# A change to a kernel

A Trainium2 kernel in raw Bass. Each change is traced through the code before it is run; then its result is given, and at the end why.

## The inputs

From the reference program:

~~~python
kernel_name = 'mk_gnn_ffn_d1_gnn_r8_e6a30b'
~~~

The reference program's inputs, by name, type and shape:

~~~text
x: float32 [6250, 256]
src: int32 [200000]
dst: int32 [200000]
L0_gnn_W: float32 [256, 256]
L0_gnn_b: float32 [256]
L0_ffn_W_gat: float32 [256, 16]
L0_ffn_att_src: float32 [4, 4]
L0_ffn_att_dst: float32 [4, 4]
L0_ffn_b_gat: float32 [16]
L0_ffn_ln_gamma: float32 [16]
L0_ffn_ln_beta: float32 [16]
L0_ffn_W1: float32 [4, 256, 512]
L0_ffn_b1: float32 [4, 512]
L0_ffn_W2: float32 [4, 512, 256]
L0_ffn_b2: float32 [4, 256]
L0_ffn_edge_index: int32 [2, 131072]
~~~

## The kernel

This version passes the check below. Parts that the changes do not touch are left out, as marked.

~~~python
import concourse.bass as bass
from concourse import mybir
from concourse.alu_op_type import AluOpType as ALU
from contextlib import ExitStack
F32 = mybir.dt.float32
BF16 = mybir.dt.bfloat16
I32 = mybir.dt.int32
ACT = mybir.ActivationFunctionType
AX = mybir.AxisListType
P = 128
KEY_BIAS = 0x10000000
FIELD = 0x1FFF
# ... lines 13 to 56 left out
PLANS = {"first": sort_plan(FIRST_W, True), "second": sort_plan(SECOND_W, True), "route": sort_plan(ROUTE_W, False)}
WIDTHS = {"first": FIRST_W, "second": SECOND_W, "route": ROUTE_W}
TURNS = {net: [s for s in PLANS[net][0] if s[0] == "turn"] for net in PLANS}
def gnn_ffn_kernel(nc, x, src, dst, gnn_W, gnn_b, W_gat, att_src, att_dst, b_gat, ln_gamma, ln_beta,
# ... lines 61 to 64 left out
    EXP, _, HID = W1.shape
    HEADS = att_src.shape[0]
    FEAT = HEADS * EXP
    ROW = FEAT + 2 * HEADS
    DX = D + ROW
    WX = DX + ROW
    NX = DX + 6
    KC = D // P
    FC = HID // P
    NB = -(-N // P)
    NBP = NB + 1
    TAIL = N - (NB - 1) * P
    CHUNKS = 2
    RAW_W = (500, 1101)
    MORE = 64
    C_E = (P * RAW_W[0], P * 1024 + MORE * (RAW_W[1] - 1024))
    C_COUNTED = (C_E[0], P * RAW_W[1])
    C_W = (FIRST_W, SECOND_W)
    assert sum(C_E) == E1
    WIN = 2
# ... lines 85 to 90 left out
    C_WINS = [-(-e // G) for e in C_E]
    C_STEPS = [w + NB - 1 for w in C_WINS]
    WIN_FROM, STEP_FROM = (0, C_WINS[0]), (0, C_STEPS[0])
    WINS, STEPS = sum(C_WINS), sum(C_STEPS)
    halves = lambda n: [(0, n)] if n <= 300 else [(0, n // 2), (n // 2, n)]
    STEP_PARTS = [halves(n) for n in C_STEPS]
# ... lines 97 to 101 left out
    HQ = 10
    DIGITS_FROM, DIGITS_END = 64, 24
    ROUTE_MARKS = 98
    MARKS = NB
    GG = EXP - 1
    CHT = 4
    NCH = NB // CHT
    REST = NB - NCH * CHT
    GW = -(-(E2 + P * MARKS) // (P * GG * NCH))
    HCOLS = E2_W
    TG = (E2 + P * MARKS) // P
    LAST_W = TG - GW * (GG * NCH - 1)
# ... lines 114 to 119 stand in the diff
    ctx = ExitStack()
    with ctx:
        dram = lambda n, s, d=F32: nc.dram_tensor(n, s, d, kind="Internal").ap()
        brow_d = dram("brow_d", (3, WX), BF16)
        keys2_d = dram("keys2_d", (P * ROUTE_W,), I32)
        h_d = dram("h_d", (NBP * P, DX))
        xT_d = dram("xT_d", (P, NBP, KC * P))
        tab_d = dram("tab_d", (P * NBP, ROW))
        y_d = dram("y_d", (NB * P, EXP, D))
        sums_d = dram("sums_d", (P * TG, ROW))
        def sb(name, shape, dt=F32):
            return ctx.enter_context(nc.sbuf_tensor(name, shape, dt))
        def sem(name):
            return ctx.enter_context(nc.semaphore(name))
        BLOCKS = {net: -(-WIDTHS[net] // P) for net in WIDTHS}
        T_W = {net: BLOCKS[net] * P for net in WIDTHS}
        SORT_AREA = max(2 * T_W["route"] + 2 * E2_W + FIRST_W * 2 + 2 * RAW_W[1] + C_STEPS[1] + 2 * HCOLS + STEPS, 11460)
        big = sb("big", [P, NBP * NX + SORT_AREA])
        nodes = big[:, 0:NBP * NX]
        nodes3 = nodes.rearrange("p (n c) -> p n c", c=NX)
        node_stats = nodes3[:, :, DX:NX]
        o = NBP * NX
# ... lines 142 to 148 left out
        edge_rows = big[:, raw_at:raw_at + 2 * FIRST_W + 2 * RAW_W[1]]
        ROWS_AT = (0, 2 * FIRST_W)
        rows_raw, cols_raw = [], []
        for c in range(CHUNKS):
            rows_raw.append(big[:, o:o + RAW_W[c]].bitcast(I32))
            cols_raw.append(big[:, o + (FIRST_W, RAW_W[1])[c]:o + (FIRST_W, RAW_W[1])[c] + RAW_W[c]].bitcast(I32))
            o += 2 * (FIRST_W, RAW_W[1])[c]
        tile_rows = [edge_rows[:, ROWS_AT[c]:ROWS_AT[c] + C_W[c]] for c in range(CHUNKS)]
        tile_cols = [edge_rows[:, ROWS_AT[c] + (FIRST_W, RAW_W[1])[c]:ROWS_AT[c] + (FIRST_W, RAW_W[1])[c] + C_W[c]].bitcast(I32)
                     for c in range(CHUNKS)]
        block_over = big[:, o:o + C_STEPS[1]]
        o += C_STEPS[1]
# ... lines 161 to 164 left out
        assert o <= NBP * NX + SORT_AREA
        area = [NBP * NX]
        def over(*shape):
            size = 1
            for d in shape:
# ... lines 170 to 172 left out
            if len(shape) == 1:
                return columns
            if len(shape) == 2:
                return columns.rearrange("p (a b) -> p a b", a=shape[0])
            return columns.rearrange("p (a b c) -> p a b c", a=shape[0], b=shape[1])
        edge_ring = over(GG, GW, ROW)
        head_row = over(ROW)
        gat_slot = over(GG, GW).bitcast(I32)
        b_first, b_in, b_reset = over(GW), over(GW), over(GW)
        e_blk = over(GW, HEADS)
        m_run = over(GW + 1, HEADS)
        expo = over(GW, 2 * HEADS)
        keep = over(GW, HEADS)
# ... lines 186 to 193 left out
        nsum = over(NB, ROW)
# ... lines 195 to 199 left out
        assert area[0] <= NBP * NX + SORT_AREA
        gathered = sb("gathered", [P, RING, WIN, DX])
        flat = gathered[:, :, :, :].rearrange("p r t c -> p (r t c)")
# ... lines 203 to 211 stand in the diff
        wraw = flat[:, 8 * D + 4 * DX:10 * D + 4 * DX].rearrange("p (k c) -> p k c", k=KC)
        wt = flat[:, 10 * D + 4 * DX:10 * D + 4 * DX + KC * WX].rearrange("p (k c) -> p k c", k=KC)
# ... lines 214 to 217 left out
        ident = sb("ident", [P, P])
        iota_c = sb("iota_c", [P, P])
# ... lines 220 to 222 left out
        bits = sb("bits", [P, 1], I32)
        sign = sb("sign", [P, 1])
# ... lines 225 to 232 stand in the diff
        ring_tab = late[32:33, 0:STEPS].bitcast(I32)
        node_tab = late[64:65, 0:STEPS].bitcast(I32)
# ... lines 235 to 237 left out
        assert 2 * STEPS + LAY_MAX <= CHT * KC * P + NBP * ROW
        xc = late[:, 0:CHT * KC * P].rearrange("p (n c) -> p n c", n=CHT)
        table = late[:, CHT * KC * P:].rearrange("p (n f) -> p n f", f=ROW)
# ... lines 241 to 247 left out
        IDX_W = GW * GG * NCH
        flags = sb("flags", [P, IDX_W + 2 * (TG + 1)])
        edge_idx = flags[:, 0:IDX_W].bitcast(I32)
# ... lines 251 to 256 stand in the diff
        brow = mid[0:1, 1216:1216 + 2 * WX].rearrange("p (a c) -> p a c", a=2)
        brow_parts = late[0:1, 0:3 * WX // 2].bitcast(BF16).rearrange("p (a c) -> p a c", a=3)
# ... lines 259 to 261 left out
        wg = sb("wg", [P, KC, ROW])
# ... lines 263 to 270 left out
        tails_t = step_iota[0:NS, 0:4 * P].rearrange("p (a c) -> p a c", a=4)
# ... lines 272 to 275 left out
        SPILL_PARTS = [(a, min(a + BANK_NODES, NB), at) for a, at in zip(range(0, NB, BANK_NODES), (6, 7, 0))]
        head_node = sb("head_node", [P, 2])
        head_i = sb("head_i", [P, 3], I32)
        ps = ctx.enter_context(nc.psum_tensor("ps", [P, 8 * 512], F32))
        bank = lambda b: ps[:, b * 512:(b + 1) * 512]
        h_banks = [ps[:, b * 512:(b + 2) * 512].rearrange("p (t c) -> p t c", t=2) for b in (2, 6)]
        ps_step = [bank(2 + j)[:, 0:DX] for j in range(PRING)]
# ... lines 283 to 288 stand in the diff
                S[name] = sem(name)
            return S[name]
        raw_in, w_in, w2_in = [s("raw_in0"), s("raw_in1")], s("w_in"), s("w2_in")
# ... lines 292 to 313 left out
        xn2_ready, xn2_turned, xT2_ready = s("xn2_ready"), s("xn2_turned"), s("xT2_ready")
        xT_stored = [s("xT_stored0"), s("xT_stored1")]
        wg_ready, wg_summed = s("wg_ready"), s("wg_summed")
# ... lines 317 to 322 stand in the diff
        head_in, block_steps, block_expo, block_exp, block_summed = (
            s("head_in"), s("block_steps"), s("block_expo"), s("block_exp"), s("block_summed"))
        block_stored = [s(f"block_stored{g}") for g in range(GG)]
# ... lines 326 to 353 left out
        UNITS = NBP // 2
# ... lines 355 to 368 left out
        stat_tiles = lambda gap: range(min(STAT_FIRST + STAT_TILES * gap, NBP), min(STAT_FIRST + STAT_TILES * (gap + 1), NBP))
        NORM_PARTS = X_PARTS
        VAR_GAP = {-(-(NORM_PARTS[m + 1] - STAT_FIRST) // STAT_TILES): m for m in (1, 2)}
        COST = {"low": 1.37, "high": 1.35, "flip": 0.5, "lay": 1.2, "tiles": 5.0, "keys": 4.0, "save": 0.3, "flags": 9.0}
        def place(entries, first, last):
            total = sum(COST.get(entry[0], 0.7) for _, entry in entries)
            where, at, spent = [], first, 0.0
            for net, entry in entries:
                at = max(at, first + int((last - first - 8) * spent / total))
# ... lines 378 to 401 left out
        for at, net, entry in SIDE:
# ... lines 403 to 412 left out
        def upper_halves(net, which):
# ... lines 414 to 416 left out
            rest = max(width - whole - d, 0)
# ... lines 418 to 433 left out
        def _(sp):
# ... lines 435 to 445 left out
            for q, a in enumerate((att_src, att_dst)):
                sp.dma_start(att[:, q, :], a.rearrange("(o h) e -> o (h e)", o=1).to_broadcast([P, FEAT])).then_inc(wg_in, 16)
# ... lines 448 to 451 left out
            for raw, edges in ((rows_raw[1], src), (cols_raw[1], dst)):
                split = C_E[0] + P * 1024
                sp.dma_start(raw[:, 0:1024], edges[C_E[0]:split].rearrange("(p t) -> p t", p=P)).then_inc(raw_in[1], 16)
                sp.dma_start(raw[0:MORE, 1024:RAW_W[1]], edges[split:E1].rearrange("(p t) -> p t", p=MORE)).then_inc(raw_in[1], 16)
# ... lines 456 to 458 left out
            for q, a in enumerate((b_gat, ln_gamma, ln_beta)):
                sp.dma_start(gpar[:, q, :], a.rearrange("(o f) -> o f", o=1).to_broadcast([P, FEAT])).then_inc(w2_in, 16)
# ... lines 461 to 478 left out
            def note_window(i, j):
                sp.wait_ge(rows_in[j], 32 * i + 32)
                sp.sem_inc(landed, 1)
            def free_window(w):
                steps = sp.value_load(free_tab[0:1, bass.ds(w, 1)], min_val=1, max_val=STEPS)
                sp.wait_ge(step_done, steps)
                sp.sem_inc(slot_free, 1)
# ... lines 486 to 509 left out
            sp.dma_start(tab_d.rearrange("(p n) f -> p n f", p=P), table[:, :, :]).then_inc(table_stored, 16)
            def store_xT(u, par):
                sp.wait_ge(xT2_ready, u + 1)
                sp.dma_start(xT_d[:, bass.ds(2 * u, 2), :], xT[:, par, :].rearrange("p (t c) -> p t c", t=2)).then_inc(xT_stored[par], 16)
# ... lines 514 to 519 left out
            def load_chunk(start, tiles):
                sp.dma_start(xc[:, 0:tiles, :], xT_d[:, bass.ds(start, tiles), :]).then_inc(xc_in, 16)
            def expert_outputs(i, start, tiles, next_start, blocks):
                for e in range(EXP):
                    if e == EXP - 1 and next_start is not None:
                        sp.wait_ge(up_done, (i + 1) * EXP * FC)
                        load_chunk(next_start, CHT)
                    sp.wait_ge(y_copied, EXP * i + e + 1)
                    sp.dma_start(y_d[bass.ds(start * P, tiles * P), e, :].rearrange("(n p) c -> p n c", p=P),
                                 yst[:, e % 2, 0:tiles, :]).then_inc(y_stored[e % 2], 16)
                    if blocks and e < GG:
                        k = (i - 1) * GG + e
                        width = LAST_W if next_start is None and e == GG - 1 else GW
                        sp.wait_ge(block_summed, k + 1)
                        sp.dma_start(sums_d.rearrange("(p t) f -> p t f", p=P)[:, bass.ds(k * GW, width), :],
                                     edge_ring[:, e, 0:width, :]).then_inc(block_stored[e], 16)
            load_chunk(NCH * CHT, REST)
            expert_outputs(0, NCH * CHT, REST, 0, False)
            with sp.Fori(1, NCH) as i:
                expert_outputs(i, (i - 1) * CHT, CHT, i * CHT, True)
            expert_outputs(NCH, (NCH - 1) * CHT, CHT, None, True)
            for e in range(2):
                sp.wait_ge(y_stored[e], 16 * (NCH + 1) * EXP // 2)
            def load_final(q, j):
                sp.dma_start(fin_slot[j].rearrange("p t e c -> p t (e c)"),
                             y_d[bass.ds(q * 2 * P, 2 * P), :, :].rearrange("(t p) e c -> p t (e c)", p=P)).then_inc(fin_in[j], 16)
# ... lines 546 to 560 left out
        def _(pool):
            nc.gpsimd.memset(nodes[:, (NB - 1) * NX:NBP * NX], 0.0).then_inc(consts, 1)
            nc.gpsimd.memset(ident[:, :], 0.0).then_inc(consts, 1)
            nc.gpsimd.memset(tri[:, :], 1.0).then_inc(consts, 1)
            pool.wait_ge(consts, 3)
            nc.gpsimd.affine_select(out=ident[:, :], in_=ident[:, :], compare_op=ALU.not_equal, fill=1.0, base=0,
                                    pattern=[[-1, P]], channel_multiplier=1).then_inc(consts, 1)
            nc.gpsimd.affine_select(out=tri[:, :], in_=tri[:, :], compare_op=ALU.is_ge, fill=0.0, base=0,
                                    pattern=[[1, P]], channel_multiplier=-1).then_inc(consts, 1)
            nc.gpsimd.memset(ones[:, :], 1.0).then_inc(consts, 1)
            nc.gpsimd.memset(zero_bf[:, :], 0.0).then_inc(consts, 1)
            nc.gpsimd.iota(iota_i[:, :], [[0, 1]], base=0, channel_multiplier=1).then_inc(consts, 1)
            nc.gpsimd.iota(iota_c[:, :], [[1, P]], base=0, channel_multiplier=0,
# ... lines 574 to 580 stand in the diff
                           allow_small_or_imprecise_dtypes=True).then_inc(consts, 1)
            nc.gpsimd.memset(ones_bf[:, :], 1.0).then_inc(consts, 1)
            def normalise(u):
# ... lines 584 to 606 left out
            for c in range(CHUNKS):
                pool.wait_ge(tiles_ready, c + 1)
                for w in range(C_WINS[c]):
# ... lines 610 to 612 left out
                    for t in range(WIN):
                        at = WIN * w + t
                        nc.gpsimd.indirect_dma_start(
                            gathered[:, n % RING, t, :], None, h_d[:, :],
                            bass.IndirectOffsetOnAxis(ap=tile_cols[c][:, at:at + 1], axis=0)).then_inc(rows_in[n % RING], 16)
            pool.wait_ge(table_stored, 16)
            pool.wait_ge(slot_ready, 1)
            nc.gpsimd.indirect_dma_start(
                head_row, None, tab_d[:, :], bass.IndirectOffsetOnAxis(ap=head_i[:, 0:1], axis=0)).then_inc(head_in, 16)
            def gather_block(i, g, width, first):
                pool.wait_ge(slot_ready, GG * i + g + 2)
                if not first:
                    pool.wait_ge(block_stored[g], 16 * i)
                pool.sem_inc(gathers_begun, 1)
                for q in range(width):
                    nc.gpsimd.indirect_dma_start(
# ... lines 629 to 640 stand in the diff
            for m in range(2):
                for n in range(NODE_PARTS[m], NODE_PARTS[m + 1]):
                    nc.gpsimd.indirect_dma_start(
                        nsum[:, n, :], None, sums_d[:, :],
                        bass.IndirectOffsetOnAxis(ap=end_idx[:, n:n + 1], axis=0)).then_inc(node_sums_in[m], 16)
        @block.scalar
        def _(act):
            turns_done = [0]
            def turn_copies(net, cur, way):
# ... lines 650 to 652 left out
                if net == "first":
                    nc.scalar.activation(to[:, 0:256], bank(0)[:, 0:256], ACT.Copy).then_inc(turn_copied, 1)
                    return
                nc.scalar.activation(to[:, 0:512], bank(0), ACT.Copy)
                act.wait_ge(turned, 2 * turns_done[0])
                nc.scalar.activation(to[:, 512:1024], bank(1), ACT.Copy)
                left = WIDTHS[net] - 1024
                if way == "F":
                    nc.scalar.activation(to[:, 1024:1024 + left], bank(7)[:, 0:left], ACT.Copy).then_inc(turn_copied, 1)
                else:
                    nc.scalar.activation(to[0:left, 1024:1152], bank(7)[0:left, 0:P], ACT.Copy).then_inc(turn_copied, 1)
            steps_seen = [0]
            def shade(net, turned_before, which):
# ... lines 666 to 670 left out
                for to, frm in upper_halves(net, which):
                    last = nc.scalar.activation(to, frm, ACT.Copy)
                last.then_inc(shaded, 1)
            def count_signs(q):
                c, b = divmod(q, NBP)
                if q == 0 or q == NBP:
# ... lines 677 to 680 left out
                nc.scalar.activation(junk[:, 0:RAW_W[c]], rows_raw[c], ACT.Sign, bias=thr[:, b:b + 1],
# ... lines 682 to 686 left out
            def copy_xT(u):
# ... lines 688 to 690 left out
                nc.scalar.activation(xT[:, u % 2, :], bank(4 + u % 2), ACT.Copy).then_inc(xT_ready, 1)
            def copy_h(u):
# ... lines 693 to 697 left out
                nc.scalar.activation(hst[:, par, :, :], h_banks[par][:, :, 0:DX], ACT.Copy).then_inc(h_copied, 1)
# ... lines 699 to 709 left out
            nc.scalar.activation(wt[:, :, DX:WX], wg[:, :, :], ACT.Copy).then_inc(wt_copied, 1)
# ... lines 711 to 736 left out
            def rows_of_step(k):
# ... lines 738 to 741 left out
                if starts_load(k):
                    n = load_count(k)
                    rows_at[:] = nc.values_load_multi_w_load_instructions(
                        row_tab[0:1, k:k + n], engines=(mybir.EngineType.Activation,), min_val=0, max_val=ROWS_AT[1] + C_W[1] - WIN,
                        skip_runtime_bounds_check_because="the table holds clamped columns")[1]
                nc.scalar.activation(step_rows[:, k % ROWS_RING, :], edge_rows[:, bass.ds(rows_at[k - load_start(k)], WIN)], ACT.Copy).then_inc(rows_ready, 1)
            def digit(q):
                if q >= HQ:
                    act.wait_ge(digit_done, q + 1 - HQ)
                nc.scalar.activation(oh_hi[:, q % HQ, :], digit_axis[:, 0:64], ACT.Sign, bias=dig_hi[:, q:q + 1])
                nc.scalar.activation(oh_lo[:, q % HQ, :], digit_axis[:, :], ACT.Sign, bias=dig_lo[:, q:q + 1]).then_inc(digit_ready, 1)
# ... lines 753 to 758 left out
            for k in range(STEPS):
# ... lines 760 to 770 left out
                if RING <= k < RING + NBP:
                    count_signs(NBP + k - RING)
            act.wait_ge(var_ready, 1)
            nc.scalar.activation(std[:, :], mv[:, :, 1], ACT.Sqrt).then_inc(std_ready, 1)
            def copy_xT2(u, par, first):
# ... lines 776 to 778 left out
                nc.scalar.activation(xT[:, par, :], bank(4 + par), ACT.Copy).then_inc(xT2_ready, 1)
            for par in range(2):
                copy_xT2(par, par, True)
            with act.Fori(1, UNITS // 2) as i:
# ... lines 783 to 789 stand in the diff
                        if not (first and e < 2):
# ... lines 791 to 796 stand in the diff
                    nc.scalar.activation(yst[:, e % 2, 0:tiles, :].rearrange("p n c -> p (n c)"),
                                         ps[:, 1024:1024 + tiles * D], ACT.Copy).then_inc(y_copied, 1)
                    if blocks and e < GG:
# ... lines 800 to 807 stand in the diff
                part = slice(NODE_PARTS[m], NODE_PARTS[m + 1])
                act.wait_ge(share_expo, m + 1)
                nc.scalar.activation(shares[:, :, part, :], shares[:, :, part, :], ACT.Exp).then_inc(share_exp, 1)
# ... lines 811 to 815 left out
                for k in (range(EARLY_TILES), range(EARLY_TILES, len(PE_TILES)))[m]:
                    if k >= DIAGS:
                        act.wait_ge(fin_mul, k - DIAGS + 1)
                    for e in range(EXP):
                        last = nc.scalar.activation(diags[:, k % DIAGS, e, :], ident[:, :], ACT.Copy, scale=gate[:, e, PE_TILES[k]:PE_TILES[k] + 1])
                    last.then_inc(diag_ready, 1)
        @block.tensor
        def _(pe):
            pe.wait_ge(consts, 4)
            pe.wait_ge(w_in, 48)
            for k in range(KC):
                for m in range(KC):
                    last = nc.tensor.transpose(bank(7)[:, (k * KC + m) * P:(k * KC + m + 1) * P],
                                               wraw[:, m, k * P:(k + 1) * P], ident[:, :])
# ... lines 830 to 832 left out
            for m in range(KC):
                last = nc.tensor.matmul(bank(6)[:, 0:ROW], ones[:, :], wg[:, m, :], start=(m == 0), stop=(m == KC - 1))
            last.then_inc(wg_summed, 1)
            pe.wait_ge(wg_ready, 2)
            for k in range(KC):
                for m in range(KC):
                    nc.tensor.matmul(bank(6)[:, k * ROW:(k + 1) * ROW], wraw[:, m, k * P:(k + 1) * P], wg[:, m, :],
                                     start=(m == 0), stop=(m == KC - 1))
            for m in range(KC):
                last = nc.tensor.matmul(bank(6)[0:1, KC * ROW:(KC + 1) * ROW], bcol[:, m:m + 1], wg[:, m, :], start=(m == 0), stop=(m == KC - 1))
            last.then_inc(wt_turned, 1)
            pe.wait_ge(wt_copied, 1)
            def turn_x(u, par, ready, turned_x, first, until):
# ... lines 846 to 848 left out
                for t in range(2 * KC):
                    last = nc.tensor.transpose(bank(4 + par)[:, t * P:(t + 1) * P], xn[:, par, t * P:(t + 1) * P], ident[:, :])
                last.then_inc(turned_x, 1)
            def multiply_h(u, par, first):
# ... lines 853 to 855 left out
                for t in range(2):
                    o = h_banks[par][:, t, 0:WX]
                    for k in range(KC):
                        at = (t * KC + k) * P
# ... lines 860 to 863 left out
            def turn(net, cur, way, lay=None):
# ... lines 865 to 869 left out
                width, blocks = WIDTHS[net], BLOCKS[net]
                order = [0, 1, 2, 3] if net == "first" else [0, 1, 2, 3, 8, 4, 5, 6, 7]
                first = 2 if net == "first" else 4
                for n, b in enumerate(order):
# ... lines 874 to 876 left out
                    rows = min(P, width - b * P)
# ... lines 878 to 883 left out
            def lay_steps(c, n):
# ... lines 885 to 892 left out
                if stage == 0:
                    pe.wait_ge(sums_ready, (c + 1) * NBP)
                    nc.tensor.matmul(tab[0:NB, 0:1], signsum[:, c, 0:NB], ones[:, 0:1], start=True, stop=True)
                    nc.tensor.matmul(tab[0:NB, 1:2], signsum[:, c, 1:NBP], ones[:, 0:1], start=True, stop=True).then_inc(count_done, 1)
# ... lines 897 to 919 left out
            def step(k):
# ... lines 921 to 928 left out
                for t in range(WIN):
                    last = nc.tensor.matmul(ps_step[k % PRING], onehot[:, k % RING, t, :], flat[:, bass.ds(slot + t * DX, DX)],
                                            start=(t == 0), stop=(t == WIN - 1))
                last.then_inc(step_done, 1)
            def digit(q):
                pe.wait_ge(digit_ready, q + 1)
                nc.tensor.matmul(ps_hist, oh_lo[:, q % HQ, :], oh_hi[:, q % HQ, :], start=False, stop=False).then_inc(digit_done, 1)
# ... lines 936 to 949 left out
            turn_x(1, 1, xn2_ready, xn2_turned, True, None)
            with pe.Fori(1, UNITS // 2) as i:
# ... lines 952 to 958 stand in the diff
                    for f in range(FC):
                        if not (first and e == 0 and f < 2):
                            pe.wait_ge(act_done, (i * EXP + e) * FC + f - 1)
                        for k in range(KC):
# ... lines 963 to 968 stand in the diff
                    for n in range(tiles):
                        y = ps[:, 1024 + n * D:1024 + (n + 1) * D]
                        for f in range(FC):
# ... lines 972 to 980 stand in the diff
            last.then_inc(tails_turned, 1)
            pe.wait_ge(runs_ready, 1)
            nc.tensor.transpose(bank(5)[:, 0:NS], run_s[:, 0:P], ident[0:NS, 0:NS])
            nc.tensor.transpose(bank(5)[:, NS:2 * NS], run_m[:, 0:P], ident[0:NS, 0:NS]).then_inc(runs_turned, 1)
            pe.wait_ge(spill_ready, 1)
            for a, b, at in SPILL_PARTS:
                last = nc.tensor.matmul(bank(at)[:, 0:(b - a) * NC], spill_lo, spill_hi[:, a:b, :].rearrange("p n f -> p (n f)"),
# ... lines 988 to 990 left out
            for k, n in enumerate(PE_TILES):
# ... lines 992 to 996 left out
                for e in range(EXP):
                    last = nc.tensor.matmul(bank(k % HELD)[:, 0:D], diags[:, k % DIAGS, e, :], fin_slot[q % FR][:, t, e, :],
# ... lines 999 to 1001 left out
        def _(dve):
            V = nc.vector
            n = [0]
            def done(ins):
                n[0] += 1
                ins.then_inc(vec, 1)
                dve.wait_ge(vec, n[0])
            turns_done, shades = [0], [0]
            def shaded_step(net, which):
# ... lines 1011 to 1015 left out
                for hi, thi in upper_halves(net, (kind, 1 - cur, d)):
                    at = frm[:, 0:T_W[net] if kind == "low" else width // (2 * d) * 2 * d]
                    if len(thi.shape) == 3:
                        whole = at.shape[1]
                        lo = at.rearrange("p (b s d) -> p b s d", s=2, d=d)[:, :, 0, :]
                        tlo = to[:, 0:whole].rearrange("p (b s d) -> p b s d", s=2, d=d)[:, :, 0, :]
                    else:
                        whole = at.shape[1]
                        lo, tlo = frm[:, whole:whole + thi.shape[1]], to[:, whole:whole + thi.shape[1]]
# ... lines 1025 to 1076 left out
            def turn_begin():
                dve.sem_inc(sort_ready, 1)
# ... lines 1079 to 1085 left out
            def layer_stats():
                dve.wait_ge(stats_in, C_STEPS[1] + 1)
# ... lines 1088 to 1091 left out
                dve.sem_inc(var_ready, 1)
# ... lines 1093 to 1098 left out
            V.memset(rows_raw[1][MORE:P, 1024:RAW_W[1]], 0x3FFF).then_inc(consts, 1)
# ... lines 1100 to 1118 left out
            def chunk_tiles(c):
                net = ("first", "second")[c]
                at = PLANS[net][1]
# ... lines 1122 to 1127 left out
                dve.sem_inc(tiles_ready, 1)
            def lay_steps(c, n):
# ... lines 1130 to 1137 left out
                if stage == 0:
# ... lines 1139 to 1148 left out
                    dve.sem_inc(steps_ready, 1)
                    done(V.tensor_scalar(split_all[0:NB, :], ones[0:NB, :], small[0:NB, 5:6], None, ALU.mult))
                elif stage == 1:
                    done(V.tensor_copy(small[0:NB, 4:5], tab[0:NB, 2:3]))
                    done(V.tensor_scalar(block_over[0:NB, 0:C_STEPS[c]], step_iota[0:NB, 0:C_STEPS[c]], small[0:NB, 4:5], None, ALU.is_ge))
                    dve.sem_inc(steps_ready, 1)
                elif stage == 2:
                    V.tensor_scalar(block_base[:, k], tab[:, 0:b - a], float(P), None, ALU.mult)
                    done(V.tensor_scalar(node_tab[:, k], tab[64:65, 0:b - a], float(NX), None, ALU.mult))
                    dve.sem_inc(steps_ready, 1)
                elif stage == 3:
# ... lines 1160 to 1170 left out
                    dve.sem_inc(steps_ready, 1)
                else:
# ... lines 1173 to 1178 left out
                    dve.sem_inc(steps_ready, 1)
                    if b == C_WINS[c]:
                        dve.sem_inc(tab_ready, 1)
# ... lines 1182 to 1224 left out
            for at, which in enumerate(FIRST_STEPS):
                if at == 16:
                    dve.wait_ge(x_in[0], 16)
                    done(tile_stats(range(STAT_FIRST)))
                    for b in range(STAT_FIRST):
                        last = V.bn_aggr(mv[:, b, :], stats[:, b, :])
                    done(last)
                    variances(0)
                if at == 20:
                    attention_weights()
                if at == 23:
                    centre_weights()
                if at == 24:
# ... lines 1238 to 1251 left out
            V.tensor_scalar(last_row[:, :], ones[:, :], ident[:, P - 1:P], None, ALU.mult)
            V.tensor_scalar_add(digit_axis[:, :], iota_c[:, :], 0.5).then_inc(digits_in, 1)
# ... lines 1254 to 1265 left out
            def route_flags():
# ... lines 1267 to 1271 left out
                V.tensor_copy(head_node[:, :], head_i[:, 1:3])
                V.tensor_scalar_min(head_i[:, 0:1], head_i[:, 0:1], N - 1)
                done(V.tensor_scalar_min(edge_idx[:, 0:TG], edge_idx[:, 0:TG], N - 1))
# ... lines 1275 to 1280 stand in the diff
                V.tensor_copy(inside[:, :], key2)
                done(V.tensor_scalar(starts[:, :], key2, -1.0, 1.0, ALU.mult, ALU.add))
            def spread(k):
# ... lines 1284 to 1286 left out
                V.scalar_tensor_tensor(out=onehot[:, k % RING, :, :], in0=ps_iota.unsqueeze(1).to_broadcast([P, WIN, P]),
                                       scalar=block_base[:, k:k + 1],
                                       in1=step_rows[:, k % ROWS_RING, :].unsqueeze(2).to_broadcast([P, WIN, P]),
                                       op0=ALU.add, op1=ALU.is_equal).then_inc(onehot_ready, 1)
            nodes_at, last_col = [None], [None]
            def block_stats(k):
                dve.wait_ge(step_added, k + 1)
                V.bn_stats(nodes[:, bass.ds(last_col[0] + DX, 6)], nodes[:, bass.ds(last_col[0], D)]).then_inc(stats_in, 1)
            def add_step(k):
# ... lines 1296 to 1298 left out
                if starts_load(k):
                    n = load_count(k)
                    nodes_at[:] = nc.values_load_multi_w_load_instructions(
                        node_tab[0:1, k:k + n], engines=(mybir.EngineType.DVE,), min_val=0, max_val=NB * NX,
                        skip_runtime_bounds_check_because="a step's block is one of the NBP blocks")[1]
# ... lines 1304 to 1306 left out
                V.tensor_tensor(nodes[:, bass.ds(col, DX)], nodes[:, bass.ds(col, DX)], ps_step[k % PRING], ALU.add).then_inc(step_added, 1)
                last_col[0] = col
            def over_features(a):
                return a.unsqueeze(2).to_broadcast([P, NBP, ROW])
            own = nodes3[:, :, D:DX]
            dve.wait_ge(h_copied, UNITS)
            done(V.tensor_copy(ps_iota, iota_c[:, :]))
            V.bn_stats(node_stats[:, NB, :], nodes3[:, NB, 0:D]).then_inc(stats_in, 1)
            done(V.tensor_tensor(own, own, over_features(std[:, :]), ALU.mult))
            for k in range(STEPS):
                for net, entry in DVE_AT[k]:
# ... lines 1318 to 1324 left out
                    elif kind == "tiles":
                        chunk_tiles(1)
                    elif kind == "keys":
# ... lines 1328 to 1332 left out
                        dve.sem_inc(sort_stepped, 1)
                    elif kind == "save":
                        dve.sem_inc(keys2_ready, 1)
                    elif kind == "flags":
                        route_flags()
                    elif kind == "flip":
                        sort_step(net, entry)
                        dve.sem_inc(sort_stepped, 1)
                    else:
                        shaded_step(net, entry)
                        if FOLLOWED[net, id(entry)]:
                            dve.sem_inc(sort_stepped, 1)
# ... lines 1345 to 1356 left out
            V.tensor_tensor(table[:, :, :], own, over_features(rstd[:, :]), ALU.mult).then_inc(table_ready, 1)
            dve.sem_inc(slot_ready, 1)
            for g in range(GG):
                V.tensor_copy(gat_slot[:, g, :], edge_idx[:, g * GW:(g + 1) * GW]).then_inc(slot_ready, 1)
# ... lines 1361 to 1366 left out
            def normalise(u, par, first):
                if not first:
                    dve.wait_ge(xn2_turned, u - 1)
                for t in range(2):
                    last = V.tensor_scalar(xn[:, par, t * D:(t + 1) * D], nodes[:, bass.ds((2 * u + t) * NX, D)],
                                           mv[:, bass.ds(2 * u + t, 1), 0:1].rearrange("p a b -> p (a b)"),
                                           rstd[:, bass.ds(2 * u + t, 1)], ALU.subtract, ALU.mult)
# ... lines 1374 to 1376 left out
            with dve.Fori(1, UNITS // 2) as i:
# ... lines 1378 to 1386 left out
            V.tensor_reduce(small[:, 0:1], starts[:, 0:TG], axis=AX.X, op=ALU.max)
            done(V.tensor_reduce(small[:, 1:2], starts[:, 1:TG + 1], axis=AX.X, op=ALU.max))
# ... lines 1389 to 1393 left out
            V.tensor_scalar(spill_lo, iota_c[:, :], head_node[:, 1:2], None, ALU.is_equal)
# ... lines 1395 to 1400 left out
            V.memset(run_s[:, 0:1], 0.0)
            dve.wait_ge(head_in, 16)
            done(V.tensor_copy(carry_dst, head_row[:, FEAT + HEADS:ROW]))
# ... lines 1404 to 1410 stand in the diff
                scores, exps, kept = e_blk[:, 0:width, :], expo[:, 0:width, :], keep[:, 0:width, :]
                waits = [0]
                def after(ins):
                    waits[0] += 1
# ... lines 1415 to 1421 stand in the diff
                V.tensor_scalar(reset, starts[:, bass.ds(k * GW, width)], NEG, None, ALU.mult)
                after(V.tensor_copy(going, inside[:, bass.ds(k * GW, width)]))
                after(V.tensor_tensor(rows[:, :, FEAT + HEADS:ROW], rows[:, :, FEAT + HEADS:ROW], over_heads(first), ALU.mult))
                for h in range(HEADS):
                    last = V.tensor_tensor_scan(scores[:, :, h], going, rows[:, :, FEAT + HEADS + h], carry_dst[:, h:h + 1], ALU.mult, ALU.add)
                after(last)
                after(V.tensor_copy(carry_dst, scores[:, width - 1, :]))
                after(V.tensor_tensor(scores, scores, rows[:, :, FEAT:FEAT + HEADS], ALU.add))
                after(V.scalar_tensor_tensor(out=scores, in0=scores, scalar=0.2, in1=scores, op0=ALU.mult, op1=ALU.max))
                for h in range(HEADS):
                    last = V.tensor_tensor_scan(m_run[:, 1:width + 1, h], reset, scores[:, :, h], m_run[:, 0, h:h + 1], ALU.add, ALU.max)
                after(last)
                V.tensor_tensor(exps[:, :, 0:HEADS], scores, m_run[:, 1:width + 1, :], ALU.subtract)
                V.tensor_tensor(exps[:, :, HEADS:2 * HEADS], m_run[:, 0:width, :], m_run[:, 1:width + 1, :], ALU.subtract).then_inc(block_expo, 1)
                dve.wait_ge(block_exp, k + 1)
                V.tensor_copy(rows[:, :, NS:ROW], m_run[:, 1:width + 1, :])
                V.tensor_copy(m_run[:, 0, :], m_run[:, width, :])
                for h in range(HEADS):
                    V.tensor_tensor(rows[:, :, h * EXP:(h + 1) * EXP], rows[:, :, h * EXP:(h + 1) * EXP],
                                    exps[:, :, h].unsqueeze(2).to_broadcast([P, width, EXP]), ALU.mult)
                V.tensor_copy(rows[:, :, FEAT:NS], exps[:, :, 0:HEADS])
                after(V.scalar_tensor_tensor(out=kept, in0=exps[:, :, HEADS:2 * HEADS], scalar=1.0, in1=over_heads(going),
                                             op0=ALU.min, op1=ALU.mult))
                for f in range(NS):
                    head = f // EXP if f < FEAT else f - FEAT
                    last = V.tensor_tensor_scan(rows[:, :, f], kept[:, :, head], rows[:, :, f], carry_sum[:, f:f + 1], ALU.mult, ALU.add)
# ... lines 1448 to 1459 stand in the diff
                V.tensor_copy(tails[:, 1, h * EXP:(h + 1) * EXP], m_run[:, 0, h:h + 1].to_broadcast([P, EXP]))
            V.tensor_copy(tails[:, 1, FEAT:NS], m_run[:, 0, :]).then_inc(tails_ready, 1)
            dve.wait_ge(tails_turned, 1)
            done(V.tensor_copy(tails_t[:, :, :].rearrange("p a c -> p (a c)"), bank(4)[0:NS, :]))
# ... lines 1464 to 1471 left out
            V.tensor_scalar(row_vals[:, 0:NS], bank(5)[:, 0:NS], small[:, 4:5], None, ALU.mult)
            V.tensor_scalar(row_vals[:, NS:NS + HEADS], bank(5)[:, NS + FEAT:2 * NS], small[:, 4:5], None, ALU.mult)
            done(V.tensor_copy(row_vals[:, NS + HEADS:NC], small[:, 4:5]))
            V.scalar_tensor_tensor(out=spill_hi, in0=iota_c[:, 0:NB].unsqueeze(2).to_broadcast([P, NB, NC]), scalar=head_node[:, 0:1],
                                   in1=row_vals.unsqueeze(1).to_broadcast([P, NB, NC]),
                                   op0=ALU.is_equal, op1=ALU.mult).then_inc(spill_ready, 1)
            dve.wait_ge(spill_done, 1)
            for a, b, at in SPILL_PARTS:
                last = V.tensor_copy(carried[:, a:b, :].rearrange("p n f -> p (n f)"), bank(at)[:, 0:(b - a) * NC])
            done(last)
            done(V.tensor_scalar(den[:, :, 0], carried[:, :, NC - 1], -1.0, -NEG, ALU.add, ALU.mult))
            done(V.tensor_tensor(m_carried, carried[:, :, NS:NS + HEADS], den[:, :, 0].unsqueeze(2).to_broadcast([P, NB, HEADS]), ALU.add))
            def gates(m):
# ... lines 1485 to 1490 left out
                points, places, pick = score[:, :, part], rank[:, :, part], chosen[:, :, part]
# ... lines 1492 to 1494 left out
                over_n = lambda a: a.unsqueeze(1).to_broadcast([P, count, FEAT])
                over_f = lambda a: a.unsqueeze(2).to_broadcast([P, count, FEAT])
                over_e = lambda a: a.unsqueeze(2).to_broadcast([P, count, EXP])
                dve.wait_ge(node_sums_in[m], 16 * count)
                done(V.tensor_tensor(maxima, sums[:, :, NS:ROW], over_max, ALU.max))
                V.tensor_tensor(share[:, 0, :, :], sums[:, :, NS:ROW], maxima, ALU.subtract)
# ... lines 1501 to 1554 left out
            def add_product(k):
                x1 = nodes3[:, PE_TILES[k], 0:D]
                dve.wait_ge(fin_mul, k + 1)
                V.tensor_tensor(x1, x1, bank(k % HELD)[:, 0:D], ALU.add).then_inc(fin_step, 1)
# ... lines 1559 to 1561 left out
            dve.sem_inc(gates_ready, 1)
# ... lines 1563 to 1565 left out
            dve.sem_inc(gates_ready, 1)
# ... lines 1567 to 1587 left out
def kernel(**inputs):
# ... lines 1589 to 1598 left out
    shape = inputs["x"].shape
# ... lines 1600 to 1603 left out
~~~

## The check

Each version is built for the chip and then run in the instruction-level simulator with its race detector on. The run must end, and the outputs must be finite and agree with the reference within bounds. A version can fail by a data race, a semaphore race, a deadlock, NaN or inf, wrong values, a read of memory that it has not written, or a refusal by the build. The simulator fills memory that was never written with NaN and refuses most reads of bytes that still belong to an earlier tile. The race detector takes semaphore waits and drains, with what follows from them, as order. Queue order serves between TensorE's matmuls and transposes, except in the row-tile case below; on another engine it does not order a compute instruction's write after an earlier compute instruction's read, whatever the distance. It also counts as data races, when nothing orders them, two engines on one PSUM bank and 32-partition quadrant, reads included; two matmuls from different row tiles of one tiling mode into one bank and quadrant; and two Pool instructions in which different Q7 cores both read or both write the same 16 partitions, the cores being counted from each operand's start partition. A wait on an engine's compute instruction covers its earlier compute instructions. Most reads of SBUF or PSUM bytes last written under another tensor's name are refused, padding included.

## Change 1, to the kernel above

~~~diff
--- before.py
+++ after.py
@@ -114,6 +114,8 @@
     block_width = lambda i, g: LAST_W if i == NCH - 1 and g == GG - 1 else GW
     assert (E2 + P * MARKS) % P == 0 and 0 < LAST_W <= GW
     BLOCK_WAITS = 9
+    PICKS = 2
+    PREPS = GG * NCH - 2
     NODE_PARTS = (0, 16, NB)
     NS = FEAT + HEADS
     NC = NS + HEADS + 1
@@ -203,9 +205,16 @@
         hidden = flat[:, 0:2 * FC * CHT * P].rearrange("p (s f c) -> p s f c", s=2, f=FC)
         mid = sb("mid", [P, RING * WIN * P])
         onehot = mid[:, :].rearrange("p (r t c) -> p r t c", r=RING, t=WIN)
-        junk = sb("junk", [P, RAW_W[1]], BF16)
+        scratch = sb("scratch", [P, 64 * HQ // 2 + P * HQ // 2 + (RAW_W[1] + 1) // 2])
+        oh_hi = scratch[:, 0:64 * HQ // 2].bitcast(BF16).rearrange("p (q c) -> p q c", q=HQ)
+        oh_lo = scratch[:, 64 * HQ // 2:(64 + P) * HQ // 2].bitcast(BF16).rearrange("p (q c) -> p q c", q=HQ)
+        junk = scratch[:, (64 + P) * HQ // 2:].bitcast(BF16)[:, 0:RAW_W[1]]
+        products = scratch[:, 0:NBP * ROW].rearrange("p (n f) -> p n f", f=ROW)
+        picked_rows = scratch[:, NBP * ROW:NBP * ROW + PICKS * ROW].rearrange("p (m f) -> p m f", f=ROW)
         yst = mid[:, :].rearrange("p (s n c) -> p s n c", s=2, n=CHT)
-        step_iota = sb("step_iota", [P, C_STEPS[1]])
+        step_iota = sb("step_iota", [P, max(C_STEPS[1], 2 * PICKS * P, 4 * P)])
+        low_hot = step_iota[:, 0:PICKS * P].rearrange("p (m c) -> p m c", m=PICKS)
+        low_hot_t = step_iota[:, PICKS * P:2 * PICKS * P].rearrange("p (m c) -> p m c", m=PICKS)
         xn = flat[:, 0:4 * D].rearrange("p (u c) -> p u c", u=2)
         xT = flat[:, 4 * D:8 * D].rearrange("p (u c) -> p u c", u=2)
         hst = flat[:, 8 * D:8 * D + 4 * DX].rearrange("p (u t c) -> p u t c", u=2, t=2)
@@ -225,8 +234,6 @@
         thr = sb("thr", [P, NBP])
         signsum = sb("signsum", [P, CHUNKS, NBP])
         zero_bf = sb("zero_bf", [P, P], BF16)
-        oh_hi = sb("oh_hi", [P, HQ, 64], BF16)
-        oh_lo = sb("oh_lo", [P, HQ, P], BF16)
         digit_axis = sb("digit_axis", [P, P])
         late = sb("late", [P, CHT * KC * P + NBP * ROW])
         wait_tab = late[0:1, 0:STEPS].bitcast(I32)
@@ -251,6 +258,11 @@
         starts = flags[:, IDX_W:IDX_W + TG + 1]
         inside = flags[:, IDX_W + TG + 1:IDX_W + 2 * (TG + 1)]
         stats = sb("stats", [P, NBP, 6])
+        pick_at = stats[:, :, :].rearrange("p n s -> p (n s)")
+        LISTED = GG * NCH - 1
+        low_of = pick_at[:, 0:LISTED * PICKS]
+        high_of = pick_at[:, LISTED * PICKS:2 * LISTED * PICKS]
+        listed = lambda a: a[:, 0:LISTED * GW].rearrange("p (b q) -> p b q", q=GW)[:, :, GW - PICKS:GW]
         mv = sb("mv", [P, NBP, 2])
         std = sb("std", [P, NBP])
         rstd = sb("rstd", [P, NBP])
@@ -283,6 +295,7 @@
         ps_hist = bank(6)[:, 0:64]
         ps_iota = bank(5)[:, 0:P]
         ps_tab = [bank(1), bank(7)]
+        ps_pick = ps[:, 4 * 512:4 * 512 + NBP * ROW]
         S = {}
         def s(name):
             if name not in S:
@@ -317,6 +330,8 @@
         table_ready, table_stored, ends_ready = s("table_ready"), s("table_stored"), s("ends_ready")
         slot_ready, gathers_begun = s("slot_ready"), s("gathers_begun")
         gat_in = [s(f"gat_in{g}") for g in range(GG)]
+        low_ready, low_turned, low_copied = s("low_ready"), s("low_turned"), s("low_copied")
+        rows_picked, rows_masked, rows_chosen = s("rows_picked"), s("rows_masked"), s("rows_chosen")
         xc_in, up_done, act_done, down_done, y_copied = (s("xc_in"), s("up_done"), s("act_done"),
                                                          s("down_done"), s("y_copied"))
         y_stored = [s("y_stored0"), s("y_stored1")]
@@ -574,7 +589,7 @@
                            allow_small_or_imprecise_dtypes=True).then_inc(consts, 1)
             nc.gpsimd.iota(thr[:, :], [[-P, NBP]], base=0, channel_multiplier=0,
                            allow_small_or_imprecise_dtypes=True).then_inc(consts, 1)
-            nc.gpsimd.iota(step_iota[:, :], [[1, C_STEPS[1]]], base=0, channel_multiplier=0,
+            nc.gpsimd.iota(step_iota[:, 0:C_STEPS[1]], [[1, C_STEPS[1]]], base=0, channel_multiplier=0,
                            allow_small_or_imprecise_dtypes=True).then_inc(consts, 1)
             nc.gpsimd.iota(mark_iota[:, :], [[1, ROUTE_MARKS]], base=0, channel_multiplier=ROUTE_MARKS).then_inc(consts, 1)
             nc.gpsimd.iota(node_iota[:, :], [[P, 64]], base=0, channel_multiplier=1,
@@ -629,12 +644,12 @@
                         edge_ring[:, g, q, :], None, tab_d[:, :],
                         bass.IndirectOffsetOnAxis(ap=gat_slot[:, g, q:q + 1], axis=0)).then_inc(gat_in[g], 16)
             for g in range(GG):
-                gather_block(0, g, GW, True)
+                gather_block(0, g, GW - PICKS if g else GW, True)
             with pool.Fori(1, NCH - 1) as i:
                 for g in range(GG):
-                    gather_block(i, g, GW, False)
+                    gather_block(i, g, GW - PICKS, False)
             for g in range(GG):
-                gather_block(NCH - 1, g, block_width(NCH - 1, g), False)
+                gather_block(NCH - 1, g, GW - PICKS if g < GG - 1 else LAST_W, False)
             for g in range(GG):
                 pool.wait_ge(block_stored[g], 16 * NCH)
             pool.wait_ge(ends_ready, 1)
@@ -783,7 +798,7 @@
                 for par in range(2):
                     copy_xT2(2 * i + par, par, False)
             copy_xT2(UNITS - 1, 0, False)
-            def expert_chunk(i, tiles, first, blocks):
+            def expert_chunk(i, tiles, first, blocks, picks=()):
                 for e in range(EXP):
                     for f in range(FC):
                         act.wait_ge(up_done, (i * EXP + e) * FC + f + 1)
@@ -791,6 +806,10 @@
                             act.wait_ge(down_done, i * EXP + e - 1)
                         nc.scalar.activation(hidden[:, e % 2, f, 0:tiles * P], bank(f % 2)[:, 0:tiles * P], ACT.Gelu,
                                              bias=b1s[:, e, f:f + 1]).then_inc(act_done, 1)
+                    if e in picks:
+                        act.wait_ge(low_turned, (i - 1) * GG + e + 1)
+                        nc.scalar.activation(low_hot_t, bank(7)[:, 0:PICKS * P].rearrange("p (m c) -> p m c", m=PICKS),
+                                             ACT.Copy).then_inc(low_copied, 1)
                     act.wait_ge(down_done, i * EXP + e + 1)
                     if not (first and e < 2):
                         act.wait_ge(y_stored[e % 2], 16 * (2 * i + e // 2))
@@ -800,8 +819,9 @@
                         act.wait_ge(block_expo, (i - 1) * GG + e + 1)
                         nc.scalar.activation(expo, expo, ACT.Exp).then_inc(block_exp, 1)
             expert_chunk(0, REST, True, False)
-            with act.Fori(1, NCH + 1) as i:
-                expert_chunk(i, CHT, False, True)
+            with act.Fori(1, NCH) as i:
+                expert_chunk(i, CHT, False, True, range(GG))
+            expert_chunk(NCH, CHT, False, True, range(1))
             act.wait_ge(run_expo, 1)
             nc.scalar.activation(run_e[:, :, :], run_e[:, :, :], ACT.Exp).then_inc(run_exp, 1)
             for m in range(2):
@@ -952,7 +972,14 @@
                 for par in range(2):
                     turn_x(2 * i + par, par, xn2_ready, xn2_turned, False, xT2_ready)
             turn_x(UNITS - 1, 0, xn2_ready, xn2_turned, False, xT2_ready)
-            def expert_chunk(i, tiles, first):
+            def pick(j, m):
+                pe.wait_ge(rows_chosen, j * PICKS + m + 1)
+                flat_table = table.rearrange("p n f -> p (n f)")
+                for a in range(0, NBP * ROW, 512):
+                    b = min(a + 512, NBP * ROW)
+                    last = nc.tensor.matmul(ps_pick[:, a:b], low_hot_t[:, m, :], flat_table[:, a:b], start=True, stop=True)
+                last.then_inc(rows_picked, 1)
+            def expert_chunk(i, tiles, first, picks=(), rest=()):
                 T = tiles * P
                 pe.wait_ge(xc_in, 16 * i + 16)
                 for e in range(EXP):
@@ -963,6 +990,15 @@
                             last = nc.tensor.matmul(bank(f % 2)[:, 0:T], w1s[:, e, k, f * P:(f + 1) * P],
                                                     xc[:, 0:tiles, k * P:(k + 1) * P], start=(k == 0), stop=(k == KC - 1))
                         last.then_inc(up_done, 1)
+                    j = (i - 1) * GG + e
+                    if e in rest:
+                        for m in range(1, PICKS):
+                            pick(j - 1, m)
+                    if e in picks:
+                        pe.wait_ge(low_ready, j + 1)
+                        for m in range(PICKS):
+                            last = nc.tensor.transpose(bank(7)[:, m * P:(m + 1) * P], low_hot[:, m, :], ident[:, :])
+                        last.then_inc(low_turned, 1)
                     pe.wait_ge(act_done, (i * EXP + e + 1) * FC)
                     if not (first and e == 0):
                         pe.wait_ge(y_copied, i * EXP + e)
@@ -972,9 +1008,14 @@
                             nc.tensor.matmul(y, hidden[:, e % 2, f, n * P:(n + 1) * P], w2s[:, e, f, :], start=(f == 0), stop=False)
                         last = nc.tensor.matmul(y, ones[0:1, :], b2s[0:1, e, :], start=False, stop=True)
                     last.then_inc(down_done, 1)
+                    if e in picks:
+                        pe.wait_ge(low_copied, j + 1)
+                        pick(j, 0)
             expert_chunk(0, REST, True)
-            with pe.Fori(1, NCH + 1) as i:
-                expert_chunk(i, CHT, False)
+            expert_chunk(1, CHT, False, range(GG), range(1, GG))
+            with pe.Fori(2, NCH) as i:
+                expert_chunk(i, CHT, False, range(GG), range(GG))
+            expert_chunk(NCH, CHT, False, range(1), range(2))
             pe.wait_ge(tails_ready, 1)
             for q in range(4):
                 last = nc.tensor.transpose(bank(4)[0:NS, q * P:(q + 1) * P], tails[:, q, :], ident[:, :])
@@ -1275,6 +1316,9 @@
                 for at, low in ((head_i[:, 0:1], head_i[:, 1:2]), (edge_idx[:, 0:TG], starts[:, 0:TG].bitcast(I32))):
                     done(V.tensor_scalar(low, at, P - 1, None, ALU.bitwise_and))
                     done(V.tensor_scalar(at, at, LOW_BITS, None, ALU.logical_shift_right))
+                    if low.shape[1] > 1:
+                        for where, index in ((low_of, low), (high_of, at)):
+                            done(V.tensor_copy(where.rearrange("p (b m) -> p b m", m=PICKS), listed(index)))
                     done(V.scalar_tensor_tensor(out=at, in0=low, scalar=float(NBP), in1=at, op0=ALU.mult, op1=ALU.add))
                 V.memset(edge_idx[:, TG:], 0)
                 done(V.tensor_scalar(key2, key2, 13, 1, ALU.logical_shift_right, ALU.bitwise_and))
@@ -1404,7 +1448,7 @@
             for e in range(EXP - 1):
                 last = V.memset(upper[:, e, e + 1:], 1.0)
             done(last)
-            def router_block(i, g, more, width=GW):
+            def router_block(i, g, more, width=GW, picked=True, prepares=True):
                 k = i * GG + g
                 over_heads = lambda a: a.unsqueeze(2).to_broadcast([P, width, HEADS])
                 first, reset, going = b_first[:, 0:width], b_reset[:, 0:width], b_in[:, 0:width]
@@ -1415,7 +1459,14 @@
                     ins.then_inc(block_steps, 1)
                     dve.wait_ge(block_steps, k * BLOCK_WAITS + waits[0])
                 rows = edge_ring[:, g, 0:width, :]
-                dve.wait_ge(gat_in[g], i * (16 * GW) + 16 * width)
+                if prepares:
+                    for m in range(PICKS):
+                        last = V.tensor_scalar(low_hot[:, m, :], iota_c[:, :], low_of[:, bass.ds((k + 1) * PICKS + m, 1)], None, ALU.is_equal)
+                    last.then_inc(low_ready, 1)
+                dve.wait_ge(gat_in[g], i * (16 * (GW - PICKS)) + 16 * (width - PICKS if picked and g else width))
+                if picked:
+                    dve.wait_ge(rows_chosen, k * PICKS + 1)
+                    V.tensor_copy(rows[:, GW - PICKS:GW, :], picked_rows)
                 if more:
                     V.tensor_copy(gat_slot[:, g, :], edge_idx[:, bass.ds((k + GG) * GW, GW)]).then_inc(slot_ready, 1)
                 V.tensor_copy(first, starts[:, bass.ds(k * GW, width)])
@@ -1448,12 +1499,26 @@
                 after(last)
                 V.tensor_copy(carry_sum, rows[:, width - 1, 0:NS]).then_inc(block_summed, 1)
                 assert waits[0] == BLOCK_WAITS
+                if prepares:
+                    for m in range(PICKS):
+                        at = k * PICKS + m
+                        dve.wait_ge(rows_picked, at + 1)
+                        dve.wait_ge(rows_chosen, at + 1)
+                        V.scalar_tensor_tensor(out=products, in0=iota_c[:, 0:NBP].unsqueeze(2).to_broadcast([P, NBP, ROW]),
+                                               scalar=high_of[:, bass.ds((k + 1) * PICKS + m, 1)],
+                                               in1=ps_pick.rearrange("p (n f) -> p n f", f=ROW),
+                                               op0=ALU.is_equal, op1=ALU.mult).then_inc(rows_masked, 1)
+                        dve.wait_ge(rows_masked, at + 1)
+                        V.tensor_reduce(picked_rows[:, m, :], products.rearrange("p n f -> p f n"), axis=AX.X, op=ALU.add).then_inc(rows_chosen, 1)
             dve.wait_ge(table_stored, 16)
-            with dve.Fori(0, NCH - 1) as i:
+            dve.sem_inc(rows_chosen, 1)
+            for g in range(GG):
+                router_block(0, g, True, GW, g > 0)
+            with dve.Fori(1, NCH - 1) as i:
                 for g in range(GG):
                     router_block(i, g, True)
             for g in range(GG):
-                router_block(NCH - 1, g, False, block_width(NCH - 1, g))
+                router_block(NCH - 1, g, False, block_width(NCH - 1, g), g < GG - 1, g == 0)
             dve.wait_ge(block_summed, GG * NCH)
             V.tensor_copy(tails[:, 0, :], carry_sum)
             for h in range(HEADS):
~~~

### Trace

1. The diff in order.
 - Constants PICKS=2 and PREPS.
 - SBUF: `scratch` merges oh_hi, oh_lo and junk, with `products` and `picked_rows` over it. `step_iota` gains low_hot and low_hot_t. `stats` is viewed as low_of and high_of.
 - PSUM: `ps_pick` from bank 4, and low_hot transposes in bank 7.
 - Six semaphores are new.
 - Pool: the iota's slice written out, and narrower gathers for some blocks.
 - ACT: copies bank 7 to low_hot_t.
 - PE: `pick`, the transposes, and chunk 1 peeled off.
 - DVE: index lists in route_flags; router_block gains `picked` and `prepares`; block group 0 is peeled.

2. Sizes. `16 * (2 * i + e // 2)` implies EXP=4, so GG=3. `64` partitions times ROUTE_MARKS=98 equals 49*128, which suggests NB=49 and NBP=50, consistent with UNITS odd. Three SPILL_PARTS with NC=6*HEADS+1 suggest HEADS=4 and ROW=24. Then NCH=12, REST=1, GG*NCH=36, LISTED=35. These are inferences.

3. Do the overlays fit? scratch is 320+640+551=1511 words. products takes 1200 and picked_rows 48, ending at 1248. low_of and high_of need 140 of the 300 words of stats. C_STEPS[1] is about 532+48=580, above 512, so low_hot and low_hot_t fit in step_iota, and the iota still writes what the old one wrote. SBUF growth is a few bytes. ps_pick is 1200 columns: banks 4, 5 and 176 columns of bank 6. `for a in range(0, NBP * ROW, 512)` cuts at 512 and 1024, both bank edges, so every matmul stays in one bank.

4. Operand rules. scalar_tensor_tensor has one PSUM tensor input, ps_pick, with iota_c and a [P,1] scalar in SBUF; the Trainium skill's PSUM page allows one PSUM tensor input on VectorE. Its advanced-details page allows one instruction to read several banks. The transposes are fp32 into fp32 PSUM. PE reads low_hot_t and table from SBUF. Nothing here is illegal.

5. Is the picked row the right one? The gather index is low*NBP+high, and tab_d is written as "(p n) f", so the row is table[low, high]. low_hot[p,c] = (c==low_p); transposed and used as lhsT it gives out[p,:] = table[low_p,:]. The mask `iota_c[:, 0:NBP]` == high, followed by the sum over n, leaves row high. The lists are copied after the AND and the shift and before edge_idx is rebuilt, so both hold the parts. `listed` takes columns GW-2 and GW-1 of blocks 0 to 34, matching `rows[:, GW - PICKS:GW, :]`. Padded rows of the table enter with factor zero and must be finite: block NB is memset to 0 by Pool, and table is a product over all of it. The left-out rstd lines cannot be checked.

6. Index range. prepares holds for k=0..33 and reads (k+1)*2+m, at most 69, within 70. picked holds for k=1..34. Block 0 and block 35 are gathered whole. Each picked block has one preparation before it.

7. gat_in totals. g=0: 16*GW at i=0, then 16*(GW-2) each. The DVE waits for i*16*(GW-2)+16*GW, since `picked and g` is 0 there; for i=1 that is 16*(2*GW-2), equal to the increments. g=1: (i+1)*16*(GW-2), equal. g=2 at i=11: 11*16*(GW-2)+16*LAST_W, with picked False, equal. Each wait needs the complete count.

8. rows_chosen. It starts at 1 from `dve.sem_inc(rows_chosen, 1)`, after the wait on table_stored. After preparation j it is 2j+3. Block k waits 2k+1, which is preparation k-1 done. In the m loop, at=2k+m waits at+1, so the previous reduce has finished before products is rewritten. `rows_masked` covers write then read. PE pick(j,m) waits 2j+m+1, so the DVE has finished reading ps_pick before it is overwritten. pick(0,0) waits 1, which also orders PE after the writing of table. Successive increments are each waited for before the next, so no wait can be met by another mix.

9. PE pick order. Chunk 1: e=0 pick(0,0); e=1 pick(0,1), pick(1,0); e=2 pick(1,1), pick(2,0). Chunk 2, e=0: pick(2,1), transposes 3, pick(3,0). A middle chunk repeats this. Chunk 12: e=0 pick(32,1), pick(33,0); e=1 pick(33,1). That is 68 picks, and the DVE waits rows_picked up to 68. ACT copies j=0..32 in the loop and 33 in the last chunk.

10. Can low_hot be overwritten early? The DVE writes it at the start of block k, having seen rows_picked 2k, which follows transposes k-1 on PE. low_hot_t: ACT waits low_turned j+1, posted after pick(j-1,1) in PE order. Matmuls complete in program order per the Trainium skill's TensorE page, so the reader is done. Bank 7: PE waited low_copied j before writing it again. All three are held by waits.

11. Is there a cycle? At chunk 1, e=1, PE issues the up matmuls and then waits rows_chosen 2 for pick(0,1). The DVE gets there once it has block_exp 1, which ACT posts after down_done of e=0; PE issued that before pick(0,0). ACT at e=0 needs low_turned 1, PE needs low_ready 1, and the DVE posts that before its gather wait. At a chunk boundary PE waits xc_in; SP loads after block_summed of e=2 and up_done of e=3. block_summed precedes the m loop, and PE at e=3 makes no pick. Pool waits block_stored, which follows block_summed. No wait points back at its own successor. At the tail, block 34 needs rows_chosen 69, supplied by pick(33,1) at e=1 before its down matmuls.

12. Copying picked_rows into edge_ring. Could SP still be storing the slot? Pool waits block_stored[g] before gathering, and the DVE waits gat_in, so the store is finished. The write touches only the last two columns, which the DMAs no longer write. The scans read them after `after(V.tensor_copy(going...))`, whose wait covers the earlier copy. picked_rows is rewritten only at the end of the block, after such waits.

13. Old tenants. Scratch was written by ACT and read by PE for digits; the DVE writes products after rows_picked, which follows low_copied (ACT) and PE's earlier work. Banks 4 and 5 were last read by copy_xT2 on ACT, before low_copied. Bank 6 histogram readers on the DVE stand before low_ready in its queue. After the chunks, tails_ready and spill_ready order banks 4 to 7. tails_t is written after tails_turned, which covers the PE reads of low_hot_t. stats is rewritten in route_flags, well after the printed bn_aggr; other readers are left out.

14. table must now live through the expert chunks. It lies in late behind xc; load_chunk writes at most CHT tiles of xc. load_final comes after y_stored, hence after pick(33,1). Left-out aliases of late and stats are the remaining doubt.

15. Weighed up, no printed line shows a fault. The riskiest new access is PE rewriting ps_pick across three banks while the DVE masks it, and `pe.wait_ge(rows_chosen, j * PICKS + m + 1)` closes it. The forecast is a pass.

Verdict before the run: it passes the check (chance of passing: 84 in 100).

### Result

The version passed the check. It also gave the right result on a Trainium2 chip.

## Why change 1 passed

A near version failed with a semaphore race:

~~~text
SemaphoreRace: DVE (I-80391) waits for semaphore $172 gat_in0 >= 896, which can be met by Pool (I-6791) (incremented it to 496), Pool (I-6794) (incremented it to 512), Pool (I-6797) (incremented it to 528), Pool (I-6800) (incremented it to 544), Pool (I-6803) (incremented it to 560), Pool (I-6806) (incremented it to 576), Pool (I-6809) (incremented it to 592), Pool (I-6812) (incremented it to 608), Pool (I-6815) (incremented it to 624), Pool (I-6818) (incremented it to 640), Pool (I-6821) (incremented it to 656), Pool (I-6824) (incremented it to 672), Pool (I-6827) (incremented it to 688), Pool (I-6830) (incremented it to 704), Pool (I-6833) (incremented it to 720), Pool (I-6836) (incremente [cut]
~~~

From that version to this one:

~~~diff
--- before.py
+++ after.py
@@ -1464,5 +1464,5 @@
                         last = V.tensor_scalar(low_hot[:, m, :], iota_c[:, :], low_of[:, bass.ds((k + 1) * PICKS + m, 1)], None, ALU.is_equal)
                     last.then_inc(low_ready, 1)
-                dve.wait_ge(gat_in[g], i * (16 * (GW - PICKS)) + 16 * (width - PICKS if picked else width))
+                dve.wait_ge(gat_in[g], i * (16 * (GW - PICKS)) + 16 * (width - PICKS if picked and g else width))
                 if picked:
                     dve.wait_ge(rows_chosen, k * PICKS + 1)
~~~

The change makes the Pool gather counts uneven, and the wait on `gat_in` must follow them. Pool gathers block 0 whole: `gather_block(0, g, GW - PICKS if g else GW, True)`. Later blocks of slot 0 gather `GW - PICKS`.

The message fixes GW. Its refused wait is 896, and the first listed increment goes to 496. The near version's wait at `i=1`, `g=0` is 16(GW-2)+16(GW-2)=896, so GW=30. Block 0 then adds 480, and 496 is the first gather of the next block on that slot. The true total is 480+448=928.

A wait for 896 can pass with two of the 58 gathers outstanding, and completions have no fixed order, so different increments can meet it. `picked and g` makes slot 0 add 16*30 once: `i * 448 + 480`, which is 928 at `i=1` and 5408 at `i=11`, exactly the increments.

The rule comes from the message: a wait must not be satisfiable by different increments, unless those it did not count are ordered after the wait or after the ones it counted. The DMA page agrees that only the full count shows that all data landed. The other new exchange, picking rows, is held by `pe.wait_ge(rows_chosen, j * PICKS + m + 1)` against the DVE's reads of `ps_pick`; its removal was not run.

The trace in hindsight. The forecast was right. Step 7 decided it: it reached `16*(2*GW-2)` for slot 0 at i=1, which is 928 with GW=30, and saw that `picked and g` supplies the extra two gathers. Recounted: rows_chosen reaches 2j+3 after preparation j, there are 68 picks, and the largest list index is 69 of 70. Step 2 inferred EXP, NB, HEADS and ROW. Steps 5, 13 and 14 rested partly on left-out lines for rstd and for aliases of `stats` and `late`; the pass settles those for the simulator, and the chip gave the right result.

To carry over. When a change shortens some DMA gathers on a shared slot but leaves the first one whole, recompute the cumulative semaphore total per slot for the first, second and last trips, and require each wait to equal everything issued so far, unless the increments it leaves out are ordered after the wait or after the ones it counts.
